# Relative-position phase: double-buffered query tiles, high and low results stacked in one tile, reordered split rows

A Trainium2 kernel in raw Bass, reviewed for correctness before it was run.

## The reference

~~~python
import numpy as np
import jax
import jax.numpy as jnp
def _softmax(x, axis=-1):
    return jax.nn.softmax(x, axis=axis)
def _gelu(x):
    return jax.nn.gelu(x, approximate=True)
def _silu(x):
    return jax.nn.silu(x)
def _sigmoid(x):
    return jax.nn.sigmoid(x)
def _layernorm(x, axis=-1, eps=1e-05):
    m = jnp.mean(x, axis=axis, keepdims=True)
    v = jnp.var(x, axis=axis, keepdims=True)
    return (x - m) / jnp.sqrt(v + eps)
def _scatter_add(tgt, idx, src, axis=0):
    return tgt.at[idx].add(src)
def _segment_sum(src, seg, n):
    return jax.ops.segment_sum(src, seg, n)
kernel_name = 'mk_metaformer_d1_conv_nhwc768_r2_ca2980'
def setup_inputs(seed: int=0):
    np.random.seed(seed)
    _w = jnp.asarray
    def _rec_inputs():
        import jax
        import jax.numpy as jnp
        _gk = jax.random.key(seed)
        x = -0.0008768 + 1.001 * jax.random.normal(jax.random.fold_in(_gk, 1), (1, 48, 48, 384), jnp.float32)
        return x
    x = _rec_inputs()
    def _L0_conv_setup():
        import jax, jax.numpy as jnp
        import numpy as np
        NUM_HEADS = 12
        def _rel_gather(rel_pos, size):
            coords = jnp.arange(size)[:, None] - jnp.arange(size)[None, :] + (size - 1)
            return rel_pos[coords]
        key = jax.random.key(seed)
        ks = jax.random.split(key, 7)
        B, H, W, C = (1, 48, 48, 384)
        hd = C // NUM_HEADS
        s = 0.02
        return {'x': jax.random.normal(ks[0], (B, H, W, C), jnp.float32), 'qkv_w': jax.random.normal(ks[1], (C, 3 * C), jnp.float32) * s, 'qkv_b': jax.random.normal(ks[2], (3 * C,), jnp.float32) * s, 'proj_w': jax.random.normal(ks[3], (C, C), jnp.float32) * s, 'proj_b': jax.random.normal(ks[4], (C,), jnp.float32) * s, 'rel_pos_h': jax.random.normal(ks[5], (2 * H - 1, hd), jnp.float32) * s, 'rel_pos_w': jax.random.normal(ks[6], (2 * W - 1, hd), jnp.float32) * s}
    _L0_conv_all = _L0_conv_setup()
    _L0_conv_in = {k: v for k, v in _L0_conv_all.items() if k in ('qkv_w', 'qkv_b', 'proj_w', 'proj_b', 'rel_pos_h', 'rel_pos_w')}
    del _L0_conv_all
    def _L0_ffn_setup():
        import jax, jax.numpy as jnp
        import numpy as np
        B, T, D = (4, 1024, 384)
        E, F, K = (8, 4 * 384, 2)
        key = jax.random.key(seed)
        ks = jax.random.split(key, 5)
        s = 0.02
        return {'x': jax.random.normal(ks[0], (B, T, D), dtype=jnp.float32), 'Wg': jax.random.normal(ks[1], (D, E), dtype=jnp.float32) * s, 'bg': jnp.zeros((E,), dtype=jnp.float32), 'W1': jax.random.normal(ks[2], (E, D, F), dtype=jnp.float32) * s, 'b1': jnp.zeros((E, F), dtype=jnp.float32), 'W2': jax.random.normal(ks[3], (E, F, D), dtype=jnp.float32) * s, 'b2': jnp.zeros((E, D), dtype=jnp.float32)}
    _L0_ffn_all = _L0_ffn_setup()
    _L0_ffn_in = {k: v for k, v in _L0_ffn_all.items() if k in ('Wg', 'bg', 'W1', 'b1', 'W2', 'b2')}
    del _L0_ffn_all
    return {'x': x, 'L0_conv_qkv_w': _L0_conv_in['qkv_w'], 'L0_conv_qkv_b': _L0_conv_in['qkv_b'], 'L0_conv_proj_w': _L0_conv_in['proj_w'], 'L0_conv_proj_b': _L0_conv_in['proj_b'], 'L0_conv_rel_pos_h': _L0_conv_in['rel_pos_h'], 'L0_conv_rel_pos_w': _L0_conv_in['rel_pos_w'], 'L0_ffn_Wg': _L0_ffn_in['Wg'], 'L0_ffn_bg': _L0_ffn_in['bg'], 'L0_ffn_W1': _L0_ffn_in['W1'], 'L0_ffn_b1': _L0_ffn_in['b1'], 'L0_ffn_W2': _L0_ffn_in['W2'], 'L0_ffn_b2': _L0_ffn_in['b2']}
def reference(x, L0_conv_qkv_w, L0_conv_qkv_b, L0_conv_proj_w, L0_conv_proj_b, L0_conv_rel_pos_h, L0_conv_rel_pos_w, L0_ffn_Wg, L0_ffn_bg, L0_ffn_W1, L0_ffn_b1, L0_ffn_W2, L0_ffn_b2):
    import jax
    import jax.numpy as jnp
    def _L0_conv_ref(x, qkv_w, qkv_b, proj_w, proj_b, rel_pos_h, rel_pos_w):
        import jax, jax.numpy as jnp
        import numpy as np
        NUM_HEADS = 12
        def _rel_gather(rel_pos, size):
            coords = jnp.arange(size)[:, None] - jnp.arange(size)[None, :] + (size - 1)
            return rel_pos[coords]
        B, H, W, C = x.shape
        nh = NUM_HEADS
        hd = C // nh
        scale = hd ** (-0.5)
        S = H * W
        qkv = x @ qkv_w + qkv_b
        qkv = qkv.reshape(B, S, 3, nh, hd).transpose(2, 0, 3, 1, 4)
        qkv = qkv.reshape(3, B * nh, S, hd)
        q, k, v = (qkv[0], qkv[1], qkv[2])
        attn = jnp.einsum('bqd,bkd->bqk', q * scale, k)
        Rh = _rel_gather(rel_pos_h, H)
        Rw = _rel_gather(rel_pos_w, W)
        qr = q.reshape(B * nh, H, W, hd)
        rel_h = jnp.einsum('bhwc,hkc->bhwk', qr, Rh)
        rel_w = jnp.einsum('bhwc,wkc->bhwk', qr, Rw)
        bias = (rel_h[..., :, None] + rel_w[..., None, :]).reshape(B * nh, S, S)
        attn = jax.nn.softmax(attn + bias, axis=-1)
        out = jnp.einsum('bqk,bkd->bqd', attn, v)
        out = out.reshape(B, nh, H, W, hd).transpose(0, 2, 3, 1, 4).reshape(B, H, W, C)
        return out @ proj_w + proj_b
    def _L0_ffn_ref(x, Wg, bg, W1, b1, W2, b2):
        import jax, jax.numpy as jnp
        import numpy as np
        B, T, D = (4, 1024, 384)
        E, F, K = (8, 4 * 384, 2)
        b, t, d = x.shape
        x_flat = x.reshape(-1, d)
        n = x_flat.shape[0]
        gates = jax.nn.softmax(x_flat @ Wg + bg, axis=-1)
        topk_g, topk_i = jax.lax.top_k(gates, K)
        combine = jnp.zeros((n, W1.shape[0]), dtype=gates.dtype)
        combine = combine.at[jnp.arange(n)[:, None], topk_i].add(topk_g)
        h = jnp.einsum('nd,edf->enf', x_flat, W1) + b1[:, None, :]
        h = jax.nn.gelu(h, approximate=False)
        y = jnp.einsum('enf,efd->end', h, W2) + b2[:, None, :]
        out = jnp.einsum('ne,end->nd', combine, y)
        return out.reshape(b, t, d)
    def _gn(v, G=32, eps=1e-05):
        B_, H_, W_, C_ = v.shape
        g = v.reshape(B_, H_, W_, G, C_ // G)
        m = jnp.mean(g, axis=(1, 2, 4), keepdims=True)
        s = jnp.var(g, axis=(1, 2, 4), keepdims=True)
        return ((g - m) / jnp.sqrt(s + eps)).reshape(v.shape)
    def _ln_c(v, eps=1e-06):
        m = jnp.mean(v, axis=-1, keepdims=True)
        s = jnp.var(v, axis=-1, keepdims=True)
        return (v - m) / jnp.sqrt(s + eps)
    def _ln_t(v, eps=1e-05):
        m = jnp.mean(v, axis=-1, keepdims=True)
        s = jnp.var(v, axis=-1, keepdims=True)
        return (v - m) / jnp.sqrt(s + eps)
    def _to_tokens(v):
        B_, H_, W_, C_ = v.shape
        return v.reshape(B_, H_ * W_, C_)
    def _from_tokens(t, like):
        return t.reshape(like.shape)
    x = x + _L0_conv_ref(_ln_c(x), L0_conv_qkv_w, L0_conv_qkv_b, L0_conv_proj_w, L0_conv_proj_b, L0_conv_rel_pos_h, L0_conv_rel_pos_w)
    t = _to_tokens(x)
    t = t + _L0_ffn_ref(_ln_t(t), L0_ffn_Wg, L0_ffn_bg, L0_ffn_W1, L0_ffn_b1, L0_ffn_W2, L0_ffn_b2)
    x = _from_tokens(t, x)
    return x
_drawn_inputs = setup_inputs
def setup_inputs(seed=0):
    import zlib
    import numpy as np
    out = dict(_drawn_inputs(seed))
    spreads = {'L0_ffn_bg': (0.0, 2.0), 'L0_ffn_b1': (0.0, 2.0), 'L0_ffn_b2': (0.0, 1.835)}
    factors = {'L0_conv_qkv_w': 8.0,
     'L0_conv_qkv_b': 6.826,
     'L0_conv_proj_w': 6.761,
     'L0_conv_proj_b': 19.401,
     'L0_conv_rel_pos_h': 8.0,
     'L0_conv_rel_pos_w': 8.0,
     'L0_ffn_Wg': 3.56,
     'L0_ffn_W1': 6.917,
     'L0_ffn_W2': 3.501}
    for name, (base, spread) in spreads.items():
        noise = np.random.default_rng([zlib.crc32(name.encode()), seed]).standard_normal(out[name].shape)
        drawn = base * np.exp(spread * noise) if base else spread * noise
        out[name] = jnp.asarray(drawn.astype(out[name].dtype))
    for name, factor in factors.items():
        out[name] = (out[name] * factor).astype(out[name].dtype)
    return out
~~~

## The kernel before

This version passed the check below.

Parts that the change does not touch are left out, as marked.

~~~python
from contextlib import ExitStack
import concourse.bass as bass
from concourse import mybir
F32 = mybir.dt.float32
F32R = mybir.dt.float32r
ACT = mybir.ActivationFunctionType
ALU = mybir.AluOpType
AX = mybir.AxisListType
P = 128
SIDE = 48
S = SIDE * SIDE
C = 384
KC = C // P
HEADS = 12
HD = C // HEADS
TILES = S // P
TB = 384
BLOCKS = S // TB
TPB = TB // P
QK_TILES = 2 * KC
HPT = P // HD
REL = 2 * SIDE - 1
VW = 2 * HD + 1
SCALE = float(HD) ** -0.5
LN1_EPS = 1e-6
LN2_EPS = 1e-5
def phase_qkv(nc, x, qkv_w, qkv_b, qkv_b_t, qk_hi_d, qk_lo_d, v_d):
    GT = 6
    LN_STEPS = 7
    with ExitStack() as ctx:
        def sb(name, shape, dt=F32):
            return ctx.enter_context(nc.sbuf_tensor(name, shape, dt))
        def sem(name):
            return ctx.enter_context(nc.semaphore(name))
# ... lines 35 to 54 left out
        ps_t = ctx.enter_context(nc.psum_tensor("ps_t", [P, KC, 512], F32))
        ps_y = ctx.enter_context(nc.psum_tensor("ps_y", [P, 3, 512], F32))
# ... lines 57 to 79 left out
        x_v = x.rearrange("(t p) c -> p t c", p=P)
        qk_hi_v = qk_hi_d.rearrange("(m p) n -> p m n", p=P)
        qk_lo_v = qk_lo_d.rearrange("(m p) n -> p m n", p=P)
        v_dv = v_d.rearrange("h p n -> p h n")
        OPB = QK_TILES + TPB
        @block.sync
        def _(sp):
# ... lines 87 to 93 left out
            for i in range(0, BLOCKS // 2):
                for par in range(2):
                    blk = 2 * i + par
                    sp.wait_ge(hi_ok, OPB * blk + QK_TILES)
                    sp.wait_ge(lo_ok, OPB * blk + QK_TILES)
                    cols = bass.ds(blk * TB, TB)
                    sp.dma_start(qk_hi_v[:, :, cols], qk_hi[par][:].bitcast(F32)).then_inc(st_out[par], 16)
                    sp.dma_start(qk_lo_v[:, :, cols], qk_lo[par][:].bitcast(F32)).then_inc(st_out[par], 16)
                    sp.wait_ge(hi_ok, OPB * blk + OPB)
                    sp.wait_ge(lo_ok, OPB * blk + OPB)
                    sp.dma_start(v_dv[:, :, bass.ds(blk * TPB * VW, TPB * VW)],
                                 v_sb[:].bitcast(F32).rearrange("p h t w -> p h (t w)")[:, :, bass.ds(blk * TPB * VW, TPB * VW)]).then_inc(st_out[par], 16)
            for par in range(2):
                sp.wait_ge(st_out[par], 48 + 24 * BLOCKS)
# ... lines 108 to 120 left out
        def _(act):
# ... lines 122 to 124 left out
            def turned_hi(blk, par):
                act.wait_ge(turned, blk + 1)
                act.copy(xt_hi[par][:], ps_t[:, :, 0:TB]).then_inc(xt_hi_ok, 1)
            def projected(i, par, last=False):
                blk = 2 * i + par
                act.wait_ge(st_out[par], 48 * i + 48)
                for m in range(QK_TILES):
                    act.wait_ge(y_ok, OPB * blk + m + 1)
                    act.activation(qk_hi[par][:, m, :], ps_y[:, m % 3, 0:TB], ACT.Identity,
                                   bias=b_qk[:, m:m + 1]).then_inc(hi_ok, 1)
                    if m == 3 and not last:
                        rooted(blk + 1, 1 - par)
                if not last:
                    turned_hi(blk + 1, 1 - par)
                for t in range(TPB):
                    act.wait_ge(vf_ok, TPB * blk + TPB + t + 1)
                    act.copy(v_sb[:, :, bass.ds(TPB * blk + t, 1), 0:HD],
                             v_f[:, t, :].rearrange("p (h a d) -> p h a d", a=1, d=HD)).then_inc(hi_ok, 1)
            rooted(0, 0)
            act.wait_ge(w_in, 16)
            for n in range(3):
                cols = slice(n * C, (n + 1) * C)
                if n == 1:
                    act.activation(w_hi[:, :, cols], w_raw[:, :, cols], ACT.Copy, scale=SCALE).then_inc(w_hi_ok, 1)
                else:
                    act.copy(w_hi[:, :, cols], w_raw[:, :, cols]).then_inc(w_hi_ok, 1)
                if n == 1:
                    turned_hi(0, 0)
# ... lines 153 to 156 left out
            projected(BLOCKS // 2 - 1, 0)
            projected(BLOCKS // 2 - 1, 1, last=True)
        @block.vector
        def _(dve):
            def row(blk, t):
                return x_sb[:, bass.ds(TPB * blk + t, 1), :].rearrange("p a c -> p (a c)")
            def step(ins, blk, n):
                ins.then_inc(ln_own, 1)
# ... lines 165 to 186 left out
            def turned_lo(blk, par):
                dve.wait_ge(xt_hi_ok, blk + 1)
                dve.tensor_tensor(xt_lo[par][:], ps_t[:, :, 0:TB], xt_hi[par][:].bitcast(F32),
                                  ALU.subtract).then_inc(xt_lo_ok, 1)
            def projected(i, par, last=False):
                blk = 2 * i + par
                for m in range(QK_TILES):
                    if m == 2 and not last:
                        measured(blk + 1, 1 - par)
                    if m == 4 and not last:
                        normalised(blk + 1, 1 - par)
                    dve.wait_ge(hi_ok, OPB * blk + m + 1)
                    dve.scalar_tensor_tensor(qk_lo[par][:, m, :], ps_y[:, m % 3, 0:TB], b_qk[:, m:m + 1],
                                             qk_hi[par][:, m, :].bitcast(F32), ALU.add, ALU.subtract).then_inc(lo_ok, 1)
                if not last:
                    turned_lo(blk + 1, 1 - par)
                for t in range(TPB):
                    dve.wait_ge(y_ok, OPB * blk + QK_TILES + t + 1)
                    dve.tensor_tensor(v_f[:, t, :], ps_y[:, t, 0:TB], b_v[:], ALU.add).then_inc(vf_ok, 1)
                for t in range(TPB):
                    dve.wait_ge(hi_ok, OPB * blk + QK_TILES + t + 1)
                    tile = bass.ds(TPB * blk + t, 1)
                    dve.tensor_tensor(v_sb[:, :, tile, HD:2 * HD],
                                      v_f[:, t, :].rearrange("p (h a d) -> p h a d", a=1, d=HD),
# ... lines 211 to 229 left out
            projected(BLOCKS // 2 - 1, 0)
            projected(BLOCKS // 2 - 1, 1, last=True)
        @block.tensor
        def _(pe):
            def transposed(blk, par):
# ... lines 235 to 239 left out
                last.then_inc(turned, 1)
            def projected(blk, par, last_block=False):
                pe.wait_ge(xt_lo_ok, blk + 1)
                hi, lo = xt_hi[par], xt_lo[par]
                for m in range(QK_TILES):
# ... lines 245 to 248 left out
                    cut = slice(m * P, (m + 1) * P)
                    for n, (w, v) in enumerate([(w_hi, hi), (w_hi, lo), (w_lo, hi)]):
                        for k in range(KC):
                            last = pe.matmul(ps_y[:, m % 3, 0:TB], w[:, k, cut], v[:, k, :],
                                             start=(n + k == 0), stop=(n == 2 and k == KC - 1))
                    last.then_inc(y_ok, 1)
                if not last_block:
                    transposed(blk + 1, 1 - par)
                for t in range(TPB):
                    pe.wait_ge(lo_ok, OPB * blk + t + 4)
                    cut = slice(t * P, (t + 1) * P)
                    for n, (v, w) in enumerate([(hi, w_hi), (hi, w_lo), (lo, w_hi)]):
                        for k in range(KC):
                            last = pe.matmul(ps_y[:, t, 0:TB], v[:, k, cut], w[:, k, 2 * C:3 * C],
                                             start=(n + k == 0), stop=(n == 2 and k == KC - 1))
                    last.then_inc(y_ok, 1)
            pe.wait_ge(ident_ok, 2)
# ... lines 266 to 271 left out
            projected(BLOCKS - 2, 0)
            projected(BLOCKS - 1, 1, last_block=True)
QB = 2 * TB
QBLOCKS = S // QB
VARIANTS = TILES // 3
VROWS = SIDE // VARIANTS
OALL_HEADS = HEADS - 2
TOP = 2 * HD + SIDE + VROWS + 1
UNITS = QBLOCKS * TILES
LEAD = 3
LOW_LEAD = 2
POOL_EVERY = 3
SHIFT = 12
RING = 4
def one_hots(pool, key_hi, key_rest, hot, done):
    made = 0
    half = SIDE // 2
    column, row, each = [[0, half], [-1, SIDE]], [[-1, half], [0, SIDE]], [[0, half], [0, SIDE]]
    row_mod = [[0, VARIANTS // 2], [-1, VROWS], [0, SIDE]]
    for keys, rows, fills in ((key_hi, P, lambda y: [(-HD, column), (-(HD + SIDE) - y, row)]),
                              (key_rest, TOP, lambda y: [(-2 * HD, column), (-(2 * HD + SIDE), row_mod), (-(TOP - 1), each)])):
        for y in (0, half):
            pool.memset(hot, 0.0).then_inc(done, 1)
            made += 1
            steps = fills(y)
            for n, (base, pattern) in enumerate(steps):
                src = hot[0:rows, :]
                dst = keys[:, y * SIDE:(y + half) * SIDE] if n == len(steps) - 1 else src
                def shaped(v):
                    return (v.rearrange("p (y x) -> p y x", x=SIDE) if len(pattern) == 2 else
                            v.rearrange("p (v y x) -> p v y x", y=VROWS, x=SIDE))
                pool.wait_ge(done, made)
                pool.affine_select(out=shaped(dst), in_=shaped(src), compare_op=ALU.not_equal, fill=1.0, base=base,
                                   pattern=pattern, channel_multiplier=1).then_inc(done, 1)
                made += 1
            pool.wait_ge(done, made)
HOT_STEPS = 14
def phase_rel(nc, rel_t, qk_hi_d, qk_lo_d, rel_hi_d, rel_lo_d, room, key_hi, key_rest):
    with ExitStack() as ctx:
        def sb(name, shape, dt=F32):
            return ctx.enter_context(nc.sbuf_tensor(name, shape, dt))
        def sem(name):
            return ctx.enter_context(nc.semaphore(name))
        K3 = 3 * HD
        NQ = HPT * SIDE
        CPB = 2
        BANKS = 8
        FILLS = 2 * SIDE // CPB
        GROUPS = HEADS // HPT
        Q_PARTS = 4
        ORDER = (1, 0)
        tab_raw = sb("tab_raw", [K3, 2, REL])
        tab_hi = sb("tab_hi", [K3, 2, REL], F32R)
        tab = sb("tab", [K3, 2, REL], F32R)
        hot = sb("hot0", [P, S // 2])
        neg_lo = sb("neg_lo", [P, 1])
        q_sb = sb("q_sb", [K3, HPT, S], F32R)
        out_hi = [room[0:SIDE, :, :].bitcast(F32R), sb("out_hi", [SIDE, HPT, S], F32R)[:]]
        out_lo = [sb(f"out_lo{a}", [SIDE, HPT, S], F32R)[:] for a in range(2)]
        ps = ctx.enter_context(nc.psum_tensor("ps", [P, BANKS, 512], F32))
        tab_in = sem("tab_in")
        mask_ok = sem("mask_ok")
        hot_ok = sem("hot_ok2")
        tab_hi_ok = sem("tab_hi_ok")
        tab_ok = sem("tab_ok")
        q_in = [sem(f"q_in{i}") for i in range(Q_PARTS)]
        ps_ok = sem("ps_ok")
        r_hi = sem("r_hi")
        r_lo = sem("r_lo")
        r_out = [sem(f"r_out{a}") for a in range(2)]
        block = ctx.enter_context(nc.Block())
        @block.sync
        def _(sp):
            for r in range(3):
                sp.dma_start(tab_raw[r * HD:(r + 1) * HD, :, :], rel_t.rearrange("a d n -> d a n")).then_inc(tab_in, 16)
            def load_q(g):
                for part in range(Q_PARTS):
                    cols = slice(part * S // Q_PARTS, (part + 1) * S // Q_PARTS)
                    for r, src in enumerate((qk_hi_d, qk_hi_d, qk_lo_d)):
                        sp.dma_start(q_sb[r * HD:(r + 1) * HD, :, cols].bitcast(F32),
                                     src[bass.ds(g * P, P), cols].rearrange("(h d) n -> d h n", d=HD)).then_inc(q_in[part], 16)
            def group(g, last=False):
                for n, a in enumerate(ORDER):
                    half = FILLS // 2
                    if n == 1 and not last:
                        sp.wait_ge(ps_ok, FILLS * (g + 1) + 1)
                        load_q(g + 1)
                    sp.wait_ge(r_hi, FILLS * g + half * (n + 1))
                    sp.wait_ge(r_lo, BANKS + FILLS * g + half * (n + 1))
                    for o, d in ((out_hi, rel_hi_d), (out_lo, rel_lo_d)):
                        sp.dma_start(d[bass.ds(g * HPT, HPT), a * SIDE:(a + 1) * SIDE, :].rearrange("h r n -> r h n"),
                                     o[a].bitcast(F32)).then_inc(r_out[a], 16)
            load_q(0)
            for g in range(0, GROUPS - 1):
                group(g)
            group(GROUPS - 1, last=True)
            for a in range(2):
                sp.wait_ge(r_out[a], 32 + 32 * GROUPS)
        @block.gpsimd
        def _(pool):
            for a in range(2):
                pool.sem_inc(r_out[a], 32)
            pool.sem_inc(ps_ok, 1)
            pool.memset(neg_lo[:], 0.0).then_inc(mask_ok, 1)
            pool.wait_ge(mask_ok, 1)
            pool.memset(neg_lo[HD:2 * HD, :], -1.0).then_inc(mask_ok, 1)
            pool.wait_ge(mask_ok, 2)
            one_hots(pool, key_hi, key_rest, hot[:], hot_ok)
        @block.tensor
        def _(pe):
            pe.wait_ge(tab_ok, 1)
            for g in range(0, GROUPS):
                for f in range(FILLS):
                    a, bank = ORDER[f // (FILLS // 2)], f % BANKS
                    if a == 1 and f * CPB % (SIDE // Q_PARTS) == 0:
                        pe.wait_ge(q_in[f * CPB // (SIDE // Q_PARTS)], 48 * g + 48)
                    pe.wait_ge(r_lo, FILLS * g + f + 1)
                    for n in range(CPB):
                        c = (f * CPB + n) % SIDE
                        own = slice(c, S, SIDE) if a == 0 else slice(c * SIDE, (c + 1) * SIDE)
                        last = pe.matmul(ps[0:SIDE, bank, n * NQ:(n + 1) * NQ],
                                         tab[:, a, SIDE - 1 - c:REL - c], q_sb[:, :, own], start=True, stop=True)
                    last.then_inc(ps_ok, 1)
        def places(o, f):
            c = f * CPB % SIDE
            v = o.rearrange("r h (y x) -> r h y x", x=SIDE)
            if ORDER[f // (FILLS // 2)] == 0:
                return v[:, :, :, c:c + CPB].rearrange("r h y c -> r c h y")
            return v[:, :, c:c + CPB, :].rearrange("r h c x -> r c h x")
        def results(bank):
            return ps[0:SIDE, bank, 0:CPB * NQ].rearrange("r (c h y) -> r c h y", c=CPB, h=HPT)
        @block.scalar
        def _(act):
            act.wait_ge(tab_in, 48)
            act.copy(tab_hi[:], tab_raw[:]).then_inc(tab_hi_ok, 1)
            for g in range(0, GROUPS):
                for f in range(FILLS):
                    a = ORDER[f // (FILLS // 2)]
                    if f % (FILLS // 2) == 0:
                        act.wait_ge(r_out[a], 32 * g + 32)
                    act.wait_ge(ps_ok, FILLS * g + f + 2)
                    act.copy(places(out_hi[a], f), results(f % BANKS)).then_inc(r_hi, 1)
        @block.vector
        def _(dve):
            dve.sem_inc(r_lo, BANKS)
            dve.wait_ge(mask_ok, 2)
            dve.wait_ge(tab_hi_ok, 1)
            dve.scalar_tensor_tensor(tab[:], tab_hi[:].bitcast(F32), neg_lo[0:K3, :], tab_raw[:], ALU.mult, ALU.add).then_inc(tab_ok, 1)
            for g in range(0, GROUPS):
                for f in range(FILLS):
                    a = ORDER[f // (FILLS // 2)]
                    dve.wait_ge(r_hi, FILLS * g + f + 1)
                    dve.tensor_tensor(places(out_lo[a], f), results(f % BANKS), places(out_hi[a], f).bitcast(F32),
                                      ALU.subtract).then_inc(r_lo, 1)
def phase_attention(nc, qk_hi_d, qk_lo_d, rel_hi_d, rel_lo_d, v_d, m_d, o_d, sums_d, key_hi0, key_rest0, room):
    with ExitStack() as ctx:
        def sb(name, shape, dt=F32):
            return ctx.enter_context(nc.sbuf_tensor(name, shape, dt))
        def sem(name):
            return ctx.enter_context(nc.semaphore(name))
        query_hi = [sb(f"query_hi{i}", [P, S], F32R) for i in range(2)]
        key_hi = [key_hi0, sb("key_hi1", [P, S], F32R)]
        key_rest = [key_rest0, sb("key_rest1", [TOP, S], F32R)]
        query_rest = [sb(f"query_rest{i}", [TOP, VARIANTS, QB], F32R) for i in range(QBLOCKS)]
        val = [sb(f"val{i}", [P, TILES, VW], F32R) for i in range(2)]
        p_hi = [sb(f"p_hi{i}", [P, 2, TB], F32R) for i in range(RING)]
        p_lo = [sb(f"p_lo{i}", [P, 2, TB], F32R) for i in range(RING)]
# ... lines 439 to 441 left out
        ident = sb("ident2", [P, P])
        o_all = room[:, 0:KC, :]
        mx = [sb(f"mx{i}", [P, 6, 6]) for i in range(QBLOCKS)]
        neg_m = [sb(f"neg_m{i}", [P, 6]) for i in range(QBLOCKS)]
        neg_mt = [sb(f"neg_mt{i}", [6, P], F32R) for i in range(QBLOCKS)]
        o_t = [sb(f"o_t{i}", [VW, 2, TB]) for i in range(2)]
        ps_s = ctx.enter_context(nc.psum_tensor("ps_s", [P, 4, 512], F32))
        ps_m = ctx.enter_context(nc.psum_tensor("ps_m", [P, 2, 512], F32))
        ps_o = ctx.enter_context(nc.psum_tensor("ps_o", [P, 2, 512], F32))
# ... lines 451 to 489 left out
        def turned_at(k, last):
            b = turn_at.get(k)
            return None if b is None or (last and b < 2) else b
        @block.sync
        def _(sp):
            def load_hi(h, par):
                rows = bass.ds(h * HD, HD)
                krows = bass.ds(C + h * HD, HD)
                sp.dma_start(key_hi[par][0:HD, :].bitcast(F32), qk_hi_d[krows, :]).then_inc(hi_in[par], 16)
                sp.dma_start(query_hi[par][0:HD, :].bitcast(F32), qk_hi_d[rows, :]).then_inc(hi_in[par], 16)
                sp.dma_start(query_hi[par][HD:P, :].bitcast(F32), rel_hi_d[bass.ds(h, 1), :, :].rearrange("a r n -> (a r) n")).then_inc(hi_in[par], 16)
            def load_kv(h, par):
                krows = bass.ds(C + h * HD, HD)
                sp.dma_start(key_rest[par][0:HD, :].bitcast(F32), qk_hi_d[krows, :]).then_inc(kv_in[par], 16)
                sp.dma_start(key_rest[par][HD:2 * HD, :].bitcast(F32), qk_lo_d[krows, :]).then_inc(kv_in[par], 16)
                sp.dma_start(val[par][:].bitcast(F32).rearrange("p t w -> p (t w)"), v_d[bass.ds(h, 1), :, :].rearrange("a p n -> (a p) n")).then_inc(kv_in[par], 16)
            def load_rest(h, b):
                rows = bass.ds(h * HD, HD)
                dst = query_rest[b]
                cols = slice(b * QB, (b + 1) * QB)
                def shared(src):
                    return src.rearrange("r (a n) -> r a n", a=1).broadcast_to([src.shape[0], VARIANTS, QB])
                rel = rel_lo_d[bass.ds(h, 1), :, cols].rearrange("a r n -> (a r) n")
                sp.dma_start(dst[0:HD, :, :].bitcast(F32), shared(qk_lo_d[rows, cols])).then_inc(rest_in[b], 16)
                sp.dma_start(dst[HD:2 * HD, :, :].bitcast(F32), shared(qk_hi_d[rows, cols])).then_inc(rest_in[b], 16)
                sp.dma_start(dst[2 * HD:2 * HD + SIDE, :, :].bitcast(F32), shared(rel[0:SIDE, :])).then_inc(rest_in[b], 16)
                sp.dma_start(dst[2 * HD + SIDE:TOP - 1, :, :].bitcast(F32),
                             rel[SIDE:2 * SIDE, :].rearrange("(v r) n -> r v n", r=VROWS)).then_inc(rest_in[b], 16)
            def load_max(h, b):
                row = m_d[bass.ds(h, 1), b * QB:(b + 1) * QB]
                sp.wait_ge(negt_ok, QBLOCKS * h + b + 1)
                sp.dma_start(row.rearrange("a (t p) -> (a t) p", p=P), neg_mt[b][:].bitcast(F32)).then_inc(m_out, 16)
# ... lines 522 to 524 left out
            def store(h, par, b):
                g = (QBLOCKS * par + b) % 2
                sp.wait_ge(acc_a, QBLOCKS * h + b + 2)
                sp.wait_ge(acc_d, QBLOCKS * h + b + 2)
                sp.dma_start(o_d[bass.ds(h * HD, HD), b * QB:(b + 1) * QB], o_t[g][0:HD, :, :].rearrange("r c n -> r (c n)")).then_inc(high_out[g], 16)
                sp.dma_start(sums_d[bass.ds(h, 1), b * QB:(b + 1) * QB],
                             o_t[g][VW - 1:VW, :, :].rearrange("r c n -> r (c n)")).then_inc(ot_out[g], 16)
            def rest(h, par):
# ... lines 533 to 570 left out
        def _(pool):
# ... lines 572 to 582 left out
            FIRST = 3 * POOL_EVERY
            JOIN = 8
            def head(h, par, last=False):
                for idx in range(FIRST - 1, UNITS + FIRST - 1, POOL_EVERY):
                    if idx < UNITS:
                        low(pool, UNITS * h + idx, par, idx)
                    elif not last:
                        low(pool, UNITS * h + idx, 1 - par, idx - UNITS)
                    n = QBLOCKS * h + idx // TILES - 1
                    if idx % TILES == JOIN and idx < UNITS and n >= 0:
                        joined(n)
            for idx in range(POOL_EVERY - 1, FIRST - 1, POOL_EVERY):
# ... lines 595 to 597 left out
            head(HEADS - 2, 0)
            head(HEADS - 1, 1, last=True)
            joined(QBLOCKS * HEADS - 1)
        @block.tensor
        def _(pe):
            def half(tp, s, c, ps):
                tile = slice(s // 3 * P, (s // 3 + 1) * P)
                keys = slice(s % 3 * QB + c * TB, s % 3 * QB + (c + 1) * TB)
                pe.matmul(ps[:, c, 0:TB], query_hi[tp][:, tile], key_hi[tp][:, keys], start=True, stop=True).then_inc(mm_ok, 1)
            def scores(n, par, idx, turn=None):
                b, j = idx // TILES, idx % TILES
                bank = 2 * (idx % 2)
                pe.wait_ge(f_ok, n + 1)
                if turn is not None:
                    pe.transpose(ps_s[0:6, bank, TB:TB + P], neg_m[turn][:], ident[:])
                for c in range(2):
                    pe.matmul(ps_s[:, bank + c, 0:TB], key_hi[par][:, j * P:(j + 1) * P],
                              query_hi[par][:, b * QB + c * TB:b * QB + (c + 1) * TB], start=True, stop=False)
                for c in range(2):
                    last = pe.matmul(ps_s[:, bank + c, 0:TB], key_rest[par][:, j * P:(j + 1) * P],
                                     query_rest[b][:, j // 3, c * TB:(c + 1) * TB], start=False, stop=True)
                last.then_inc(s_ok, 1)
            def pv(h, par, idx):
                j, r = idx % TILES, (2 * par + idx) % RING
                pe.wait_ge(*lo_done(h, idx))
                for part in (p_hi, p_lo):
                    for c in range(2):
                        last = pe.matmul(ps_o[0:VW, c, 0:TB], val[par][:, j, :], part[r][:, c, :],
                                         start=(j == 0 and part is p_hi), stop=(j == TILES - 1 and part is p_lo))
                last.then_inc(pv_ok, 1)
            def head(h, par, last=False):
                for k in range(UNITS):
                    if k % TILES == TILES - 1:
                        pv(h, par, k)
                    up, idx = unit_at(par, k)
                    if not (last and up != par):
                        turn = turned_at(k, last)
                        if idx == 0:
                            pe.wait_ge(kv_in[up], 48 * ((h + 1) // 2 + 1))
                        if idx % TILES == 0:
                            pe.wait_ge(rest_in[idx // TILES], 80 * (h + 1 + (up != par)))
                        if turn is not None:
                            pe.wait_ge(neg_ok, QBLOCKS * (h + (turn < 2)) + turn + 1)
                        scores(UNITS * h + k + LEAD, up, idx, turn)
                    tp, s = chunk_at(h, par, k)
                    maxima = not (last and tp != par)
                    number = 2 * (UNITS * (h + 1) + k - SHIFT)
                    if maxima:
# ... lines 646 to 678 left out
            head(HEADS - 2, 0)
            head(HEADS - 1, 1, last=True)
        @block.scalar
        def _(act):
            def exps(h, par, idx, turn=None):
# ... lines 684 to 687 left out
                act.activation(p_hi[r][:], ps_s[:, bank:bank + 2, 0:TB], ACT.Exp).then_inc(hi_ok, 1)
                if turn is not None:
                    act.copy(neg_mt[turn][:], ps_s[0:6, bank, TB:TB + P]).then_inc(negt_ok, 1)
                if UNITS * h + idx >= 2:
                    act.wait_ge(*(lo_done(h, idx - 2) if idx >= 2 else lo_done(h - 1, idx - 2 + UNITS)))
                act.activation(p_f[idx % 2], ps_s[:, bank:bank + 2, 0:TB], ACT.Exp).then_inc(f_ok, 1)
            def head(h, par, last=False):
                for k in range(UNITS):
                    if k % TILES == TILES - 1:
# ... lines 697 to 703 left out
                    up, idx = unit_at(par, k)
                    if not (last and up != par):
                        exps(h + (up != par), up, idx, turned_at(k, last))
            act.sem_inc(acc_a, 1)
# ... lines 708 to 716 left out
            head(HEADS - 2, 0)
            head(HEADS - 1, 1, last=True)
        @block.vector
        def _(dve):
            def negated(count, s):
                if s % TILES == TILES - 1:
                    dve.wait_ge(mx_ok, 2 * count + 2)
                    dve.tensor_reduce(neg_m[s // TILES][:], mx[s // TILES][:], AX.X, ALU.max, negate=True).then_inc(neg_ok, 1)
            def reduce_half(count, s, c):
                dve.wait_ge(mm_ok, 2 * count + c + 1)
                col = s % 3 * 2 + c
                dve.tensor_reduce(mx[s // TILES][:, s // 3 % 6, col:col + 1], ps_m[:, c, 0:TB], AX.X, ALU.max).then_inc(mx_ok, 1)
            def reduce_both(s, ps):
# ... lines 730 to 732 left out
                negated(s, s)
            def head(h, par, last=False):
                for k in range(UNITS):
                    if k % TILES == TILES - 1:
# ... lines 737 to 743 left out
                    tp, s = chunk_at(h, par, k)
                    maxima = not (last and tp != par)
                    number = UNITS * (h + 1) + k - SHIFT
                    if maxima:
                        reduce_half(number, s, 0)
                    up, idx = unit_at(par, k, LOW_LEAD)
                    if not (last and up != par) and idx % POOL_EVERY < POOL_EVERY - 1:
                        low(dve, UNITS * h + k + LOW_LEAD, up, idx)
                    if maxima:
# ... lines 753 to 763 left out
            head(HEADS - 2, 0)
            head(HEADS - 1, 1, last=True)
EXPERTS = 8
TOP_K = 2
FF = 4 * C
CHUNKS = 3
FCH = FF // CHUNKS
FB = FCH // P
PIECE = KC * FCH
SLOTS = 43
ROWS = SLOTS + 1
PIECES = 2 * CHUNKS
RAWS = 4
MIDDLE = 1.5 * 2.0 ** 30
ROOM_AT = 16512
PERSIST_AT = ROOM_AT + HPT * S * 4
RING_AT = 81888
HALF = 4 * CHUNKS * PIECE
WORK_AT = RING_AT + TILES * C * 4
FIRST_AT = RING_AT + HALF * 4
# ... lines 784 to 797 left out
class Sparse:
    def __init__(self, nc, ctx, w1_u, b1_t, w2_u, b2, out):
        def sem(name):
            return ctx.enter_context(nc.semaphore(name))
# ... lines 802 to 825 left out
    def load_piece(self, sp, i):
        e, part = i // PIECES, i % PIECES
        src = (self.w1_u, self.w2_u)[part % 2]
        u = e * CHUNKS + part // 2
        sp.dma_start(self.raw[i % RAWS][:], src[u:u + 1, :, :].rearrange("a p n -> (a p) n")).then_inc(self.raw_in[i % RAWS], 16)
    def split_piece(self, engine, i):
        e, part = i // PIECES, i % PIECES
        base = (1 - e % 2) * HALF + part % 2 * (2 * CHUNKS * PIECE) + part // 2 * PIECE
        hi = self.ring[:, base:base + PIECE]
        lo = self.ring[:, base + CHUNKS * PIECE:base + (CHUNKS + 1) * PIECE]
# ... lines 836 to 840 left out
def phase_proj(nc, x, o_d, sums_d, rec_d, proj_w, proj_b, room, moe):
    with ExitStack() as ctx:
        def sem(name):
            return ctx.enter_context(nc.semaphore(name))
        FLAT = HEADS * S // P
        o_all = room[:, 0:KC, :]
        rsum = room[0:HEADS, KC, :]
        x1, stats = moe.x1, moe.stats
        sb = Place(nc, WORK_AT, FIRST_AT)
# ... lines 850 to 858 left out
        ps_r = ctx.enter_context(nc.psum_tensor("ps_r", [P, KC, 512], F32))
        ps_y = ctx.enter_context(nc.psum_tensor("ps_y2", [P, TPB, 512], F32))
# ... lines 861 to 864 left out
        X_LOADS = BLOCKS // 2
# ... lines 866 to 917 left out
        def _(pe):
            def spread_block(blk):
                pe.wait_ge(of_ok, blk + 1)
                for c in range(KC):
                    last = pe.matmul(ps_r[:, c, 0:TB], spread[:, c, :], rsum[:, bass.ds(blk * TB, TB)],
                                     start=True, stop=True)
                last.then_inc(spread_ok, 1)
            def product(blk, par):
                pe.wait_ge(olo_ok, blk + 1)
                for t in range(TPB):
                    pe.wait_ge(x1_ok, TPB * blk + t + 1)
                    cut = slice(t * P, (t + 1) * P)
                    for n, (v, w) in enumerate([(o_hi, w_hi), (o_hi, w_lo), (o_lo, w_hi)]):
                        for k in range(KC):
                            last = pe.matmul(ps_y[:, t, 0:C], v[par][:, k, cut], w[:, k, :],
                                             start=(n + k == 0), stop=(n == 2 and k == KC - 1))
                    last.then_inc(y_ok, 1)
            pe.wait_ge(spread_made, 3)
# ... lines 936 to 957 left out
        def _(dve):
            def normalised(blk, par):
                dve.wait_ge(spread_ok, blk + 1)
                dve.tensor_tensor(o_f[par][:], ps_r[:, :, 0:TB], o_all[:, :, bass.ds(blk * TB, TB)], ALU.mult).then_inc(of_ok, 1)
                dve.wait_ge(ohi_ok, blk + 1)
                dve.tensor_tensor(o_lo[par][:], o_f[par][:], o_hi[par][:].bitcast(F32), ALU.subtract).then_inc(olo_ok, 1)
            def added(blk):
                dve.wait_ge(x_ok, blk + 1)
                for t in range(TPB):
                    dve.wait_ge(y_ok, TPB * blk + t + 1)
                    row = x1[:, bass.ds(TPB * blk + t, 1), :].rearrange("p a c -> p (a c)")
                    dve.tensor_tensor(row, ps_y[:, t, 0:C], row, ALU.add).then_inc(x1_ok, 1)
            def measured(blk):
# ... lines 971 to 991 left out
def phase_gates(nc, gate_w, gate_b, xn_d, moe):
    with ExitStack() as ctx:
        def sem(name):
            return ctx.enter_context(nc.semaphore(name))
        x1, stats, ident = moe.x1, moe.stats, moe.ident
        TK = TOP_K * TILES
# ... lines 998 to 1064 left out
        ps_t = [ctx.enter_context(nc.psum_tensor(f"ps_t{i}", [P, KC, 512], F32)) for i in range(2)]
        ps_g = ctx.enter_context(nc.psum_tensor("ps_g", [P, 2, 512], F32))
# ... lines 1067 to 1111 left out
        def _(pool):
# ... lines 1113 to 1118 left out
            pool.memset(turn[:], 1.0).then_inc(const_ok, 1)
            pool.iota(many[:], [[P, TILES]], base=0, channel_multiplier=0, allow_small_or_imprecise_dtypes=True).then_inc(const_ok, 1)
            pool.memset(one_e[:], 1.0)
            pool.iota(each_row[:], [[1, P]], base=0, channel_multiplier=0, allow_small_or_imprecise_dtypes=True)
# ... lines 1123 to 1141 left out
        def _(pe):
# ... lines 1143 to 1148 left out
            pe.wait_ge(ident_ok, 2)
            def step(i, par, last=False):
                blk = 2 * i + par
                pe.wait_ge(tlo_ok, blk + 1)
# ... lines 1153 to 1176 left out
            pe.matmul(ps_g[:, 1, 0:EXPERTS * TILES], ones[:], flat, start=True, stop=True)
            pe.matmul(ps_g[:, 0, 0:EXPERTS * TILES], before[:], flat, start=True, stop=True).then_inc(count_ok, 1)
            pe.wait_ge(comb_ok, 1)
            for t in range(TILES):
# ... lines 1181 to 1232 left out
        def _(dve):
            n_own = [0]
            def step(ins):
                n_own[0] += 1
                ins.then_inc(own, 1)
                dve.wait_ge(own, n_own[0])
            dve.sem_inc(lt_ok, 2)
            for t in range(TILES):
# ... lines 1241 to 1356 left out
def phase_experts(nc, xn_d, moe):
    UNITS_F = SLOTS * CHUNKS
    H_RING = 3
    G_RING = 4
    with ExitStack() as ctx:
        def sem(name):
            return ctx.enter_context(nc.semaphore(name))
# ... lines 1364 to 1374 left out
        ps_z = ctx.enter_context(nc.psum_tensor("ps_z", [P, 2, 512], F32))
        ps_h = ctx.enter_context(nc.psum_tensor("ps_h", [P, 2, FB, P], F32))
        ps_o = ctx.enter_context(nc.psum_tensor("ps_o3", [P, 2, 512], F32))
        ps_x = ctx.enter_context(nc.psum_tensor("ps_x", [P, 512], F32))
# ... lines 1379 to 1398 left out
        def _(pool):
            def gather(s):
                needs(pool, x_t, s - G_RING + 1)
                pool.indirect_dma_start(out=x_g[s % G_RING][:], out_offset=None, in_=xn_d[:, :],
                                        in_offset=bass.IndirectOffsetOnAxis(ap=moe.gidx[:, s:s + 1], axis=0),
                                        bounds_check=S - 1, oob_is_err=True).then_inc(x_in[s % G_RING], 16)
            def x_low(s):
                pool.wait_ge(xf_ok, s + 1)
# ... lines 1407 to 1540 left out
        def _(dve):
            for e in range(1, EXPERTS):
# ... lines 1543 to 1546 left out
                for part in range(PIECES):
                    if e > 1:
                        dve.wait_ge(y_ok if part % 2 else z_ok, end + part // 2)
                    moe.split_piece(dve, e * PIECES + part)
def program(nc, x, qkv_w, qkv_b, qkv_b_t, proj_w, proj_b, rel_t, gate_w, gate_b, w1_u, b1_t, w2_u, b2, out):
    def dram(name, shape):
        return nc.dram_tensor(name, shape, F32).ap()
# ... lines 1554 to 1565 left out
    with ExitStack() as ctx:
        room = ctx.enter_context(nc.sbuf_tensor("room", [P, HPT, S], F32))
        with ExitStack() as keys:
            key_hi = keys.enter_context(nc.sbuf_tensor("key_hi0", [P, S], F32R))
            key_rest = keys.enter_context(nc.sbuf_tensor("key_rest0", [TOP, S], F32R))
# ... lines 1571 to 1576 left out
def kernel(**inputs):
# ... lines 1578 to 1598 left out
    aps = {k: nc.dram_tensor(k, v.shape, mybir.dt.from_np(v.dtype), kind="ExternalInput").ap() for k, v in laid.items()}
    out = nc.dram_tensor("out", (S + P, C), F32, kind="ExternalOutput").ap()
# ... lines 1601 to 1604 left out
~~~

## The change

The change keeps two query tiles in SBUF, so that the loads for the first two head groups go out at once and a later group's load overlaps the compute of the group before it. The SBUF for the second tile comes from stacking the rounded result and its remainder in one tile, at partitions 0 to 47 and 64 to 111, with one of the two stacked tiles still taken from `room`. The three contraction row blocks become query-high, query-low, query-high, and the mask that forms the table remainder moves to the third block to match. Group indices become plain slices in an unrolled loop.

~~~diff
--- before.py
+++ after.py
@@ -324,18 +324,20 @@
         tab_hi = sb("tab_hi", [K3, 2, REL], F32R)
         tab = sb("tab", [K3, 2, REL], F32R)
         hot = sb("hot0", [P, S // 2])
         neg_lo = sb("neg_lo", [P, 1])
-        q_sb = sb("q_sb", [K3, HPT, S], F32R)
-        out_hi = [room[0:SIDE, :, :].bitcast(F32R), sb("out_hi", [SIDE, HPT, S], F32R)[:]]
-        out_lo = [sb(f"out_lo{a}", [SIDE, HPT, S], F32R)[:] for a in range(2)]
+        LOW_AT = 64
+        q_sb = [sb(f"q_sb{i}", [K3, HPT, S], F32R) for i in range(2)]
+        out_both = [room[0:LOW_AT + SIDE, :, :].bitcast(F32R), sb("out_both", [LOW_AT + SIDE, HPT, S], F32R)[:]]
+        out_hi = [o[0:SIDE] for o in out_both]
+        out_lo = [o[LOW_AT:LOW_AT + SIDE] for o in out_both]
         ps = ctx.enter_context(nc.psum_tensor("ps", [P, BANKS, 512], F32))
         tab_in = sem("tab_in")
         mask_ok = sem("mask_ok")
         hot_ok = sem("hot_ok2")
         tab_hi_ok = sem("tab_hi_ok")
         tab_ok = sem("tab_ok")
-        q_in = [sem(f"q_in{i}") for i in range(Q_PARTS)]
+        q_in = [[sem(f"q_in{n}_{i}") for i in range(Q_PARTS)] for n in range(2)]
         ps_ok = sem("ps_ok")
         r_hi = sem("r_hi")
         r_lo = sem("r_lo")
         r_out = [sem(f"r_out{a}") for a in range(2)]
@@ -344,28 +346,27 @@
         def _(sp):
             for r in range(3):
                 sp.dma_start(tab_raw[r * HD:(r + 1) * HD, :, :], rel_t.rearrange("a d n -> d a n")).then_inc(tab_in, 16)
             def load_q(g):
+                if g >= 2:
+                    sp.wait_ge(ps_ok, FILLS * (g - 1) + 1)
                 for part in range(Q_PARTS):
                     cols = slice(part * S // Q_PARTS, (part + 1) * S // Q_PARTS)
-                    for r, src in enumerate((qk_hi_d, qk_hi_d, qk_lo_d)):
-                        sp.dma_start(q_sb[r * HD:(r + 1) * HD, :, cols].bitcast(F32),
-                                     src[bass.ds(g * P, P), cols].rearrange("(h d) n -> d h n", d=HD)).then_inc(q_in[part], 16)
-            def group(g, last=False):
+                    for r, src in enumerate((qk_hi_d, qk_lo_d, qk_hi_d)):
+                        sp.dma_start(q_sb[g % 2][r * HD:(r + 1) * HD, :, cols].bitcast(F32),
+                                     src[g * P:(g + 1) * P, cols].rearrange("(h d) n -> d h n", d=HD)).then_inc(q_in[g % 2][part], 16)
+            load_q(0)
+            load_q(1)
+            for g in range(GROUPS):
                 for n, a in enumerate(ORDER):
                     half = FILLS // 2
-                    if n == 1 and not last:
-                        sp.wait_ge(ps_ok, FILLS * (g + 1) + 1)
-                        load_q(g + 1)
                     sp.wait_ge(r_hi, FILLS * g + half * (n + 1))
                     sp.wait_ge(r_lo, BANKS + FILLS * g + half * (n + 1))
                     for o, d in ((out_hi, rel_hi_d), (out_lo, rel_lo_d)):
-                        sp.dma_start(d[bass.ds(g * HPT, HPT), a * SIDE:(a + 1) * SIDE, :].rearrange("h r n -> r h n"),
+                        sp.dma_start(d[g * HPT:(g + 1) * HPT, a * SIDE:(a + 1) * SIDE, :].rearrange("h r n -> r h n"),
                                      o[a].bitcast(F32)).then_inc(r_out[a], 16)
-            load_q(0)
-            for g in range(0, GROUPS - 1):
-                group(g)
-            group(GROUPS - 1, last=True)
+                if g + 2 < GROUPS:
+                    load_q(g + 2)
             for a in range(2):
                 sp.wait_ge(r_out[a], 32 + 32 * GROUPS)
         @block.gpsimd
         def _(pool):
@@ -373,9 +374,9 @@
                 pool.sem_inc(r_out[a], 32)
             pool.sem_inc(ps_ok, 1)
             pool.memset(neg_lo[:], 0.0).then_inc(mask_ok, 1)
             pool.wait_ge(mask_ok, 1)
-            pool.memset(neg_lo[HD:2 * HD, :], -1.0).then_inc(mask_ok, 1)
+            pool.memset(neg_lo[2 * HD:3 * HD, :], -1.0).then_inc(mask_ok, 1)
             pool.wait_ge(mask_ok, 2)
             one_hots(pool, key_hi, key_rest, hot[:], hot_ok)
         @block.tensor
         def _(pe):
@@ -383,15 +384,16 @@
             for g in range(0, GROUPS):
                 for f in range(FILLS):
                     a, bank = ORDER[f // (FILLS // 2)], f % BANKS
                     if a == 1 and f * CPB % (SIDE // Q_PARTS) == 0:
-                        pe.wait_ge(q_in[f * CPB // (SIDE // Q_PARTS)], 48 * g + 48)
+                        part = f * CPB // (SIDE // Q_PARTS)
+                        pe.wait_ge(q_in[g % 2][part], 48 * (g // 2) + 48)
                     pe.wait_ge(r_lo, FILLS * g + f + 1)
                     for n in range(CPB):
                         c = (f * CPB + n) % SIDE
                         own = slice(c, S, SIDE) if a == 0 else slice(c * SIDE, (c + 1) * SIDE)
                         last = pe.matmul(ps[0:SIDE, bank, n * NQ:(n + 1) * NQ],
-                                         tab[:, a, SIDE - 1 - c:REL - c], q_sb[:, :, own], start=True, stop=True)
+                                         tab[:, a, SIDE - 1 - c:REL - c], q_sb[g % 2][:, :, own], start=True, stop=True)
                     last.then_inc(ps_ok, 1)
         def places(o, f):
             c = f * CPB % SIDE
             v = o.rearrange("r h (y x) -> r h y x", x=SIDE)
~~~

## The check

The check is the build for the chip, then a run in the instruction-level simulator with its race detector on. The run must end, and the outputs must be finite and agree with the reference within bounds. The ways it can end:

A. it passes
B. a data race: two accesses to the same memory (SBUF, PSUM or DRAM) that nothing orders, a PSUM bank conflict among them
C. a semaphore race: a wait that different increments can meet, or an increment or clear that is not ordered with a wait and can change what the wait sees
D. deadlock or hang: instructions wait on each other for ever, whether the build finds the cycle, the simulator stops, or the run times out
E. NaN or inf turns up in an output or on the way
F. wrong values: finite, but they differ from the reference by more than the check allows
G. a read of memory that was never written or still holds another tile's data, or an access out of bounds
H. the build refuses the kernel: no space, an operand or instruction that the hardware rules do not allow, or a check of the builder such as low-precision accumulation
I. the chip stops the program with an error

## The review, before the run

With the constants filled in, GROUPS = 3, FILLS = 48, BANKS = 8, HD = 32 and K3 = 96.

**Query tiles (highest risk).** Groups 0 and 2 share `q_sb[0]`; group 1 has `q_sb[1]`.
- Only `load_q(2)` overwrites live data. It first runs `sp.wait_ge(ps_ok, FILLS * (g - 1) + 1)`, which is 49.
- `ps_ok` gets 1 from the pool and one per fill, so 49 means that all 48 fills of group 0 are complete.
- The pool's increment precedes its `neg_lo` memsets. PE starts only after `tab_ok`, which needs `mask_ok` at 2, so a 49th PE increment cannot stand in for the pool's.
- The write-after-write between `load_q(0)` and `load_q(2)` is ordered too, since PE waited on `q_in[0]` before those fills.

**`q_in` counts.** Each part semaphore gets three DMAs of 16.
- PE waits for `48 * (g // 2) + 48`: 48 on set 0, 48 on set 1, then 96 on set 0. These match the loads issued.
- The waits fall at f = 0, 6, 12, 18, giving parts 0 to 3. Row c reads columns from 48c and each part holds 576 columns, or 12 rows, so the right part is awaited. The a = 0 half follows all four.

**Deadlock.** SP issues loads 0 and 1, stores group 0, issues load 2, then stores groups 1 and 2. Group 0's stores need only load 0. PE can enter group 1 without SP's help. Group 2's load follows group 0's stores, which do not depend on group 2. No cycle exists.

**Result tiles.** ACT writes partitions 0 to 47. DVE reads them and writes 64 to 111. The written partitions are disjoint, and `places` gives fills f and f+1 different columns or different tiles, so ACT on fill f+1 beside DVE on fill f does not collide in these tiles.
- Reuse by the next group is guarded by `act.wait_ge(r_out[a], 32 * g + 32)`: 32 seeded plus two stores of 16 per group. DVE inherits that order through `r_hi`.
- Both stores wait on `r_hi` and `r_lo`. The final wait is 128 = 32 + 32 * 3, so `room` is drained before the phase ends.
- Partitions 48 to 63 are neither written nor read.

**PSUM.** The bank recycling wait on `r_lo` is unchanged; 48 is a multiple of 8, so f % 8 stays aligned over groups.

**Row pairing.** `tab = tab_hi * neg_lo + tab_raw`. With -1 now on rows 64 to 95, blocks 0 and 1 hold the rounded table and block 2 holds the remainder. Queries are high, low, high. The products are high by high, high by low and remainder by high, the same three terms as before.

**Operand rules.** The DVE subtract has one PSUM input and one SBUF input, both starting at partition 0. The Trainium skill's VectorE page puts the hang and the compiler refusal on two SBUF inputs in different quadrants, which this is not. Only the output starts elsewhere, at 64, a quadrant boundary, and 64 + 48 = 112 fits. The page's held-instruction model may cost time there, not correctness. The pool memset at 64 for 32 rows is aligned.

**Space.** One [., 4, 2304] fp32 tile is 36,864 bytes per partition. The local large tiles fall from four to three, so space use drops. Four more semaphores are negligible.

**Indices and dtypes.** `src[g * P:(g + 1) * P, cols]` reaches rows 0 to 383, the query rows. The DMA views keep their bitcasts. `places` receives a three-dimensional access pattern as before. Every use of `q_sb` now indexes `g % 2`.

**Least trusted place.** `places(out_lo[a], f)` written at partition 64 from inputs at partition 0, along with the partial index `o[LOW_AT:LOW_AT + SIDE]` on a bitcast view. Both look legal; a builder rule against either would be the most plausible failure.

Chances: A 89%, B 3%, C 1%, D 1%, E 0.5%, F 2%, G 0.5%, H 2.5%, I 0.5%.

Forecast: A

## The result

The version passed the check. It also gave the right result on a Trainium2 chip.

## Which parts matter

Each of these was run through the same check:

- the change without its part at lines 348 to 358 (from `for part in range(Q_PARTS):`) of the kernel before: deadlocked ("DeadlockException: Deadlock detected! / simulate(): machine quiescent with 29 timeline(s) still parked — deadlock: /   core 0 I-1207: parked on SemWait { wait: SyncWait { sync_type: semaphore, id: 141, ant_name: Some("r_out0"), wait_mode: sem_ge_imm, wait_value: Some(128), wait_reg: None }, receive_overhead_ns: 0 }")
- the change without its part at lines 377 to 377 (from `pool.memset(neg_lo[HD:2 * HD, :], -1.0).then_inc(mask_ok, 1)`) of the kernel before: gave wrong values ("output 0 (1, 48, 48, 384): relative error 7.829e-01 (under 2e-2 is asked for); farthest at (0, 42, 0, 87): 35.11323928833008 for -7.433199882507324")

## Why

**Query tiles.** `load_q(2)` overwrites `q_sb[0]`, which group 0's matmuls read. Its guard `sp.wait_ge(ps_ok, FILLS * (g - 1) + 1)` asks for 49, made of the pool's one increment and PE's 48 for group 0.

A second order covers the same ground. SP reaches `load_q(2)` only after its wait for `r_hi` at 48, and ACT makes that 48th increment only after `act.wait_ge(ps_ok, FILLS * g + f + 2)`, again 49 at f = 47. By count, then, the guard repeats an order that already holds. A version without it was not run.

**Load semaphores.** `load_q(0)` and `load_q(1)` are issued back to back, so each part can have six DMAs in flight. Each tile has its own set, `q_in[g % 2][part]`, so 48 on set 0 can come only from group 0's three DMAs. Group 2's increments cannot help, because `load_q(2)` comes after group 0's fills. PE then waits for 96 on set 0.

One shared set would have been the small slip: a wait for 48 could then be met by a mixture of both groups' completions. The Trainium skill's page "DMA: Bandwidth & Descriptors" asks for one semaphore per in-flight slot for this reason. That slip was not run.

**The calls that start the work.** The run without the part at lines 348 to 358 deadlocked. If those lines go back and the rest of the change stays, `load_q` and `group` are defined, but `group` is not called and `load_q` is called only from inside `group`. SP then issues the `tab_raw` loads and, next in code order, reaches `sp.wait_ge(r_out[a], 32 + 32 * GROUPS)`.

For a = 0 that is a wait for 128 on `r_out0`, the wait in the message. ACT's waits on the same semaphore are only 32, 64 and 96. The pool's `sem_inc` gives 32, and the missing 96 would come from store DMAs placed in the uncalled `group`. PE, at its first `q_in` wait, wants loads that are never issued. The message agrees with this reading. The run shows that the calls are needed; it does not test each new wait on its own.

**Row pairing.** `tab` is `tab_hi * neg_lo + tab_raw`, so a mask of 0 gives the rounded table and a mask of -1 gives the remainder. With queries ordered high, low, high, the remainder must sit on a block whose query is high, here rows 64 to 95.

With the mask put back to `neg_lo[HD:2 * HD, :]`, the three products become high by high, remainder by low, and high by high again. The bias comes out about doubled. That run gave a relative error of 7.829e-01 against a bound of 2e-2, so source order and mask have to move together.

**Stacked results.** ACT writes partitions 0 to 47 and DVE writes 64 to 111, with `LOW_AT = 64` and SIDE = 48. An offset of 32 would have put the remainder over high rows 32 to 47 (not run).

Reuse by the next group waits on `r_out[a]` at `32 * g + 32`. That is the whole total at that point, because group g's stores come later. Those stores wait for both `r_hi` and `r_lo`, so DVE's writes are covered as well.

**PSUM.** PE's wait for `r_lo` at `FILLS * g + f + 1`, with 8 seeded, means the fill eight earlier has been drained. Eight banks are enough.

**Not settled.** No run isolates the stacking, the split of `q_in`, or the `ps_ok` guard. These rest on counting and on the passing check. No timing is shown.

## On a chip

The version also gave the right result on a Trainium2 chip, so the partition-64 output from inputs at partition 0 is borne out there. The Trainium skill's page "VectorE: DVE Perf Modes" puts the hang on an instruction with two SBUF tensor inputs in different quadrants, and this subtract reads one input from PSUM. How much time the quadrant change costs is shown by nothing above.

## The review in hindsight

The forecast was right. Two steps decided it: pairing the moved mask with the new query order, which the wrong-values run confirms, and following SP from the loads through the stores to the final wait of 128.

There are two omissions, and neither makes a step wrong. On `q_in` the review says "These match the loads issued", which checks totals but not whose increments meet the wait. Under Query tiles it had shown that `load_q(2)` comes after all of group 0's fills; it did not add that those increments therefore cannot meet the wait for 48. It also gave the `ps_ok` guard as the order for the overwrite, without seeing that SP's earlier `r_hi` wait already implies it. The place it trusted least, the partition-64 write, held in the check and on the chip.

## What to carry to other kernels

When the row blocks of a contraction are reordered, list the products block by block: both operands must be permuted alike, and a mask left behind gave finite values with a relative error of 7.829e-01. When a buffer is doubled and both loads go out at once, give each slot its own semaphore and check whose increments can meet each wait, not only the totals. When a helper function is unrolled into a loop, make sure the calls survive: a final wait on stores that nobody issues ends in deadlock.
